# A change to a kernel

A Trainium2 kernel in raw Bass. Each change is traced through the code before it is run; then its result is given, and at the end why.

## The inputs

From the reference program:

~~~python
kernel_name = 'mk_macaron_d2_jaxref_r4_87f14c'
~~~

The reference program's inputs, by name, type and shape:

~~~text
L0_attn_x: float32 [4, 1024, 256]
L0_attn_W_qkv: float32 [768, 256]
L0_attn_W_o: float32 [256, 256]
L0_ffn_W_router: float32 [256, 4]
L0_ffn_W1: float32 [4, 256, 1024]
L0_ffn_b1: float32 [4, 1024]
L0_ffn_Wo: float32 [1024, 256]
L0_ffn_bo: float32 [256]
L0_ffn_ln_gamma: float32 [256]
L0_ffn_ln_beta: float32 [256]
L1_attn_Wqkv: float32 [256, 768]
L1_attn_bqkv: float32 [768]
L1_attn_gamma_q: float32 [256]
L1_attn_beta_q: float32 [256]
L1_attn_gamma_k: float32 [256]
L1_attn_beta_k: float32 [256]
L1_attn_Wo: float32 [256, 256]
L1_attn_bo: float32 [256]
L1_ffn_w_gate: float32 [704, 256]
L1_ffn_w_up: float32 [704, 256]
L1_ffn_w_down: float32 [256, 704]
~~~

## The kernel

This version passes the check below. Parts that the changes do not touch are left out, as marked.

~~~python
from contextlib import ExitStack
from dataclasses import dataclass
import concourse.bass as bass
from concourse import mybir
F32 = mybir.dt.float32
BF16 = mybir.dt.bfloat16
I32 = mybir.dt.int32
U32 = mybir.dt.uint32
ALU = mybir.AluOpType
ACT = mybir.ActivationFunctionType
AX = mybir.AxisListType
P = 128
# ... lines 13 to 29 left out
NEG = -1e30
# ... lines 31 to 78 left out
    for _, order, which, i, tail in sorted(events, key=lambda e: e[:4]):
# ... lines 80 to 89 left out
def reuse(eng, sem, t, per=1, back=2):
# ... lines 91 to 93 left out
    def __init__(self, eng, sem, per, pause=None, tiles=1):
        self.eng, self.sem, self.per, self.pause, self.tiles = eng, sem, per, pause, tiles
# ... lines 96 to 127 left out
def setup_phase(nc, st, sem):
    made = sem("setup_made")
    with nc.Block() as block:
# ... lines 131 to 136 left out
        def _(pool):
# ... lines 138 to 142 left out
            pool.memset(st.hide_k_after_q[:], 0.0).then_inc(made, 1)
# ... lines 144 to 156 left out
            pool.affine_select(out=st.hide_k_after_q[:], in_=st.hide_k_after_q[:], compare_op=ALU.is_ge,
                               fill=NEG, base=0, pattern=[[-1, P]], channel_multiplier=1).then_inc(made, 1)
# ... lines 159 to 175 left out
def route(nc, st, sem, tag, ctx, plan, psT, psY, psA, psL, psFirst, area=None):
    names = ("yturned yevac projected joined moment rooted normed turned evacuated logit choice ranked placed masked "
             "scattered_first scattered halved b1_turned "
             "placing1 table1 placing2 table2 ordered tabled").split()
    (yturned, yevac, projected, joined, moment, rooted, normed, turned, evacuated, logit, choice, ranked, placed, masked,
# ... lines 181 to 191 left out
    sb = lambda n, s, d=F32: ctx.enter_context(nc.sbuf_tensor(tag + n, s, d))
# ... lines 193 to 202 left out
    group_sum, before = sb("group_sum", [P, EXPERTS]), two("before", [P, EXPERTS])
# ... lines 204 to 236 left out
    def vector(dve):
        moment_chain = Chain(dve, moment, MOMENTS, st.pause[:])
# ... lines 239 to 244 left out
        def measure(t, p):
# ... lines 246 to 251 left out
            if g >= 2:
                dve.wait_ge(normed, t - G)
# ... lines 254 to 263 left out
        def norm(t, p):
            i = t // G % 2
            dve.wait_ge(rooted, t // G + 1)
            for j in range(G):
                normalize(dve, XN[:, t + j, :], st.X[:, t + j, :], moments[i][:, j, :], rstd[i][:, j:j + 1]).then_inc(normed, 1)
# ... lines 269 to 305 left out
    def scalar(act):
        def evacuate(t, p):
            act.wait_ge(turned, t + 1)
            reuse(act, logit, t)
            act.activation(xnT[p % 2].rearrange("p k q -> p (k q)"), psT[:, 0:D],
                           ACT.Copy).then_inc(evacuated, 1)
# ... lines 312 to 316 left out
    def gpsimd(pool):
        def root(t, p):
            g = t // G
            i = g % 2
            pool.wait_ge(moment, MOMENTS * (g + 1))
            if g >= 2:
                pool.wait_ge(normed, t - G)
            pool.tensor_tensor(rstd[i][:], moments[i][:, :, 1], st.minus_half[:].broadcast_to([P, G]),
                               ALU.pow).then_inc(rooted, 1)
# ... lines 326 to 331 left out
    def tensor(pe):
# ... lines 333 to 344 left out
        def turn(t, p):
            pe.wait_ge(normed, t + 1)
            reuse(pe, evacuated, t, back=1)
            for k in range(KD):
                mm = pe.transpose(psT[:, k * P:(k + 1) * P], XN[:, t, k * P:(k + 1) * P], st.ident[:])
            mm.then_inc(turned, 1)
        def router(t, p):
            pe.wait_ge(evacuated, t + 1)
# ... lines 353 to 543 left out
def experts(nc, st, sem, tag, ctx, r, psT, psH, psY, fp4=None, ring=TILES, w1=None):
    names = "turned evacuated up set_bias gelu down out rooted normed scaled rowed arrived joined".split()
    (turned, evacuated, up, set_bias, gelu, down, out, rooted, normed, scaled, rowed, arrived, joined) = (sem(tag + n) for n in names)
# ... lines 547 to 555 left out
    sb = lambda n, s, d=F32: ctx.enter_context(nc.sbuf_tensor(tag + n, s, d))
# ... lines 557 to 578 left out
    def sync(sp):
        def load(t, p):
            reuse(sp, turned, t)
# ... lines 582 to 598 left out
    def tensor(pe):
        def turn(t, p):
            pe.wait_ge(x_in[p], 8 * (t - p) + 16)
            reuse(pe, evacuated, t, back=1)
# ... lines 603 to 610 left out
            mm.then_inc(turned, 1)
        def up_proj(t, p, half):
            if half == 0:
                pe.wait_ge(evacuated, t + 1)
# ... lines 615 to 637 left out
    def scalar(act):
        def evacuate(t, p):
            act.wait_ge(turned, t + 1)
            reuse(act, up, t, UP)
            act.activation(xsT[p][:].rearrange("p k q -> p (k q)"), psT[:, 0:D],
                           ACT.Copy).then_inc(evacuated, 1)
# ... lines 644 to 655 left out
    def vector(dve):
# ... lines 657 to 665 left out
        def finish(t, p):
# ... lines 667 to 670 left out
            reuse(dve, rooted, t)
# ... lines 672 to 675 left out
        def norm(t, p):
            dve.wait_ge(rooted, t + 1)
            normalize(dve, y[p][:], y[p][:], moments[p][:], rstd[p][:]).then_inc(normed, 1)
# ... lines 679 to 712 left out
            c.link(dve.tensor_tensor(gap, number, begun, ALU.subtract))
            c.link(dve.scalar_tensor_tensor(out=new, in0=gap, scalar=float(P), in1=new, op0=ALU.mult, op1=ALU.add))
            c.link(dve.tensor_tensor(gap, st.latest[:, :, 0:TILES].rearrange("p e t -> p t e"), begun, ALU.subtract))
            c.done(dve.scalar_tensor_tensor(out=old, in0=gap, scalar=float(P), in1=old, op0=ALU.mult, op1=ALU.add))
        def pick_new(t, p):
            dve.wait_ge(rowed, 16)
            c = place_chain.at(0)
            c.n = 16
            c.link(dve.scalar_tensor_tensor(out=new, in0=new, scalar=-float(P), in1=old, op0=ALU.add,
                                            op1=ALU.subtract))
            c.link(dve.scalar_tensor_tensor(out=gap, in0=begun, scalar=float(P), in1=region, op0=ALU.mult, op1=ALU.add))
            c.link(dve.tensor_tensor(gap, st.place[:].unsqueeze(2).broadcast_to([P, TILES, EXPERTS]), gap, ALU.is_gt))
            c.link(dve.tensor_tensor(new, new, gap, ALU.mult))
            c.done(dve.tensor_tensor(old, old, new, ALU.add))
        def place_results(t, p):
            dve.wait_ge(rowed, 21)
            c = place_chain.at(0)
            c.n = 21
            c.link(dve.tensor_tensor(old, old, region, ALU.subtract))
            c.link(dve.tensor_tensor(old, old, st.onehot[:], ALU.mult))
            c.link(dve.tensor_reduce(rows[:], old, AX.X, ALU.add))
            c.done(dve.scalar_tensor_tensor(out=st.result_row[:], in0=rows[:], scalar=-1.0, in1=st.place[:], op0=ALU.add,
                                            op1=ALU.add))
            c.end()
        places = (find_latest, find_last, add_slots, pick_new, place_results)
        return ([(3, finish), (0, take_bias)] + [(0, quantize_weights)] * (fp4 is not None) +
                [(r.done_at + 1 + i, part, SLOTS) for i, part in enumerate(places)] +
                [(3.75, norm)] + [(3.75, set_spare_rows, SLOTS)] * (fp4 is None))
    def gpsimd(pool):
        chain = Chain(pool, scaled, SCALE)
        def root(t, p):
            pool.wait_ge(out, OUT * (t + 1))
            reuse(pool, normed, t)
            pool.tensor_tensor(rstd[p][:], moments[p][:, 1:2], st.minus_half[:], ALU.pow).then_inc(rooted, 1)
        def scale(t, p):
            c = chain.at(t)
            pool.wait_ge(normed, t + 1)
            if t == 0 and r.halved:
                pool.wait_ge(*r.halved)
            if not isinstance(t, int) or t >= 2:
                pool.wait_ge(stored[p], 8 * (t - p))
            c.link(pool.tensor_tensor(yo[p][:], y[p][:], st.gamma[:], ALU.mult))
            c.done(pool.tensor_tensor(yo[p][:], yo[p][:], st.beta[:], ALU.add))
            c.end()
        return [(3.5, root), (4, scale)]
    def fetch_at(t):
        return max(FIRST_TILES + 7.25 + 0.5 * t, t + 8)
    def gather(pool):
        def fetch(t, p):
            slots = max(t, FIRST_TILES - 1) + EXPERTS
            if t == 0:
                pool.wait_ge(rowed, ROWED)
            pool.wait_ge(stored[0], 16 * ((slots + 1) // 2))
            pool.wait_ge(stored[1], 16 * (slots // 2))
            if t >= ring:
                pool.wait_ge(joined, t - ring + 1)
            pool.indirect_dma_start(st.gathered[:, t % ring, :], None, st.sorted_y[0:slots * P, :],
                                    bass.IndirectOffsetOnAxis(ap=st.result_row[:, t:t + 1], axis=0)
                                    ).then_inc(landed[t // GATHERED % 2], 16)
        def relay(t, p):
            pool.wait_ge(landed[t // GATHERED % 2], 16 * GATHERED * (t // GATHERED // 2 + 1))
            pool.sem_inc(arrived, GATHERED)
        return [(fetch_at, fetch), (lambda t: fetch_at(t + GATHERED - 1) + 1, relay, GATHERED)]
    def load_gelu(act):
        act.activation(gT[0][:, 0, 0:1], st.minus_half[:], ACT.Gelu)
    ends = Store()
    ends.load_gelu = load_gelu
    ends.w1, ends.gT, ends.arrived, ends.joined = w1, gT, arrived, joined
    ends.evacuated, ends.gelu, ends.finished = (evacuated, SLOTS), (gelu, UP * SLOTS), (out, OUT * SLOTS)
    ends.measured_at = lambda t: fetch_at(t + GATHERED - 1) + 1.25
    return Part(SLOTS, 2, sync=sync, tensor=tensor, scalar=scalar, vector=vector, gpsimd=gpsimd), gather, ends
def load_block(sp, st, sq, sk, it, r):
    for side, stack, part in ((0, sq, QROWS[r]), (1, sk, KROWS[r])):
        src = st.qk_parts[part, side, it:it + 1, :, :].rearrange("o (h d) t -> d (o h) t", d=HD)
        sp.dma_start(stack[it % 3][r * HD:(r + 1) * HD, :, :], src).then_inc(st.stacked[it % 3], 16)
def score_pieces():
    pieces = []
    for qt in range(BT):
        for c in range(1 + qt // (BT // 2)):
            n = min(512, (qt + 1) * P - c * 512)
# ... lines 793 to 801 stand in the diff
    if diagonal:
        at = out[:, 0:heads * n].rearrange("p (h k) -> p h k", h=heads)[:, :, n - P:n]
        mm = pe.matmul(at, st.ident_bf[:], st.hide_k_after_q[:].unsqueeze(1).broadcast_to([P, heads, P]),
                       start=False, stop=True, skip_group_check=True)
# ... lines 806 to 816 stand in the diff
    FIRST_BATCH = BT // G
    QBANKS, SBANKS = len(psQ), len(psS)
    pieces = score_pieces()
    stored = [sem(tag + f"stored{c}") for c in range(CH)]
    MOMENTS = 3
    sb = lambda n, s, d=F32: ctx.enter_context(nc.sbuf_tensor(tag + n, s, d))
    stats = [sb(f"stats{i}", [P, G, 6]) for i in (0, 1)]
    moments = [sb(f"moments{i}", [P, G, 2]) for i in (0, 1)]
    rstd = [sb(f"rstd{i}", [P, G]) for i in (0, 1)]
    xnT = [sb(f"xnT{i}", [P, KD, G * P]) for i in (0, 1)]
    hi = [sb(f"hi{i}", [P, G * P], BF16) for i in range(CH)]
    mid = [sb(f"mid{i}", [P, G * P], BF16) for i in range(CH)]
    low = [sb(f"low{i}", [P, G * P], BF16) for i in range(CH)]
    remainder = [sb(f"remainder{i}", [P, G * P]) for i in (0, 1)]
    ring = st.gathered.shape[1]
    def normalize_vector(dve):
        chain = Chain(dve, moment, MOMENTS, st.pause[:])
        def measure(t, p):
            g, i = t // G, t // G % 2
            c = chain.at(g)
            dve.wait_ge(arrived, t + G)
            if g >= 2:
                dve.wait_ge(normed, t - G)
            tiles = st.X[:, t:t + G, :]
            ins = dve.tensor_tensor(tiles, st.gathered[:, t % ring:t % ring + G, :], tiles, ALU.add)
            ins.then_inc(joined, G)
            dve.wait_ge(joined, t + G)
            dve.memset(c.pause, 0.0)
            for j in range(G):
                ins = dve.bn_stats(stats[i][:, j, :], st.X[:, t + j, :])
            c.link(ins)
            dve.memset(c.pause, 0.0)
            for j in range(G):
                ins = dve.bn_aggr(moments[i][:, j, :], stats[i][:, j, :])
            c.link(ins)
            c.done(dve.tensor_scalar(moments[i][:, :, 1], moments[i][:, :, 1], LN_EPS, None, ALU.add))
            c.end()
        def norm(t, p):
            g, i = t // G, t // G % 2
            dve.wait_ge(rooted, g + 1)
            for j in range(G):
                normalize(dve, st.V[:, t + j, :], st.X[:, t + j, :], moments[i][:, j, :],
                          rstd[i][:, j:j + 1]).then_inc(normed, 1)
        return [(measured_at, measure, G), (lambda t: measured_at(t) + 1, norm, G)]
    def normalize_gpsimd(pool):
        def root(t, p):
            g, i = t // G, t // G % 2
            pool.wait_ge(moment, MOMENTS * (g + 1))
            if g >= 2:
                pool.wait_ge(normed, t - G)
            pool.tensor_tensor(rstd[i][:], moments[i][:, :, 1], st.minus_half[:].broadcast_to([P, G]),
                               ALU.pow).then_inc(rooted, 1)
        return [(lambda t: measured_at(t) + 0.5, root, G)]
    chunks = lambda first, stage: [(first + c / CH, lambda g, p, c=c: stage(g, p, c)) for c in range(CH)]
    def vector(dve):
        def take_rest(g, p, c):
            n = g * CH + c
            dve.wait_ge(high, n + 1)
            if n >= 2:
                dve.wait_ge(cut, n - 1)
            if g > 0:
                dve.wait_ge(stored[c], 48 * g)
            dve.tensor_tensor(remainder[c % 2][:], psQ[n % QBANKS], hi[c][:], ALU.subtract).then_inc(rest, 1)
            dve.wait_ge(rest, 2 * n + 1)
            dve.tensor_copy(mid[c][:], remainder[c % 2][:]).then_inc(rest, 1)
        return chunks(1.2, take_rest)
    def gpsimd(pool):
        def parts(g, p, c):
            n = g * CH + c
            pool.wait_ge(rest, 2 * (n + 1))
            if g > 0:
                pool.wait_ge(stored[c], 48 * g)
            pool.tensor_tensor(low[c][:], remainder[c % 2][:], mid[c][:], ALU.subtract).then_inc(cut, 1)
        return chunks(1.25, parts)
    def sync(sp):
        def store(g, p, c):
            sp.wait_ge(cut, g * CH + c + 1)
            side, half = c // KD, c % KD
            for part, src in enumerate((hi, mid, low)):
                dst = st.qk_parts[part, side, (g - p) * 2 + 2 * half:(g - p) * 2 + 2 * half + 2, :,
                                  p * G * P:(p + 1) * G * P]
                sp.dma_start(dst.rearrange("a r t -> (a r) t"), src[c][:]).then_inc(stored[c], 16)
        def load_stacks(g, p, c):
            n = (g - FIRST_BATCH) * CH + c
            if n == 0:
                for s in stored:
                    sp.wait_ge(s, 48 * FIRST_BATCH)
            if 0 <= n < len(QROWS) // 2:
                for r in (2 * n, 2 * n + 1):
                    load_block(sp, st, st.sq, st.sk, 0, r)
            n -= 2 * CH
            if 0 <= n < len(QROWS):
                load_block(sp, st, st.sq, st.sk, 1, n)
        return chunks(1.3, store) + chunks(1.3, load_stacks)
    def tensor(pe):
        def turn(g, p, j):
            n = g * G + j
            pe.wait_ge(normed, n + 1)
            if n >= 1:
                pe.wait_ge(evacuated, n)
            for k in range(KD):
                mm = pe.transpose(psT[:, k * P:(k + 1) * P], st.V[:, n, k * P:(k + 1) * P], st.ident[:])
            mm.then_inc(turned, 1)
        def project(g, p, c):
            n = g * CH + c
            if c == 0:
                pe.wait_ge(evacuated, (g + 1) * G)
            if n == 0:
                pe.wait_ge(st.weights_loaded, 16 * WEIGHT_LOADS)
            if n == QBANKS - 1:
                pe.wait_ge(*free_q)
            if n >= QBANKS:
                pe.wait_ge(rest, 2 * (n - QBANKS) + 1)
            for k in range(KD):
                mm = pe.matmul(psQ[n % QBANKS], st.w_qkv[:, k, c * P:(c + 1) * P], xnT[p][:, k, :],
                               start=k == 0, stop=k == KD - 1)
            mm.then_inc(qk, 1)
            if n >= 1:
                pe.wait_ge(v_out, n)
            for k in range(KD):
                mm = pe.matmul(psV[:, 0:D], xnT[p][:, k, c * P:(c + 1) * P],
                               st.w_qkv[:, k, 2 * D:3 * D], start=k == 0, stop=k == KD - 1)
            mm.then_inc(v_ready, 1)
        return chunks(0, turn) + chunks(1, project)
    def scalar(act):
        def evacuate(g, p, j):
            if j == 0:
                reuse(act, v_ready, g, G)
            act.wait_ge(turned, g * G + j + 1)
            act.activation(xnT[p][:, :, j * P:(j + 1) * P], psT[:, 0:D].rearrange("p (k q) -> p k q", k=KD),
                           ACT.Copy).then_inc(evacuated, 1)
        def take(g, p, c):
            n = g * CH + c
            act.wait_ge(qk, n + 1)
            if g > 0:
                act.wait_ge(stored[c], 48 * g)
            act.activation(hi[c][:], psQ[n % QBANKS], ACT.Copy).then_inc(high, 1)
            act.wait_ge(v_ready, n + 1)
            act.activation(st.V[:, n, :], psV[:, 0:D], ACT.Copy).then_inc(v_out, 1)
        return chunks(0, evacuate) + chunks(1, take)
    def scores_tensor(pe):
        def score(u, p):
            if u == 0:
                pe.wait_ge(st.stacked[0], 192)
                for condition in free_s:
                    pe.wait_ge(*condition)
            if u >= SBANKS:
                pe.wait_ge(reduced, u - SBANKS + 1)
            score_queries(pe, st, psS[u % SBANKS], st.sq[0], st.sk[0], pieces[u]).then_inc(scored, 1)
# ... lines 966 to 971 stand in the diff
    def end(sp):
        for s in stored:
            sp.wait_ge(s, 48 * NG)
    parts = Part(NG, 2, sync=sync, tensor=tensor, scalar=scalar, vector=vector, gpsimd=gpsimd)
    return parts, Part(len(pieces), 1, tensor=scores_tensor, vector=scores_vector), normalize_vector, normalize_gpsimd, end
def first_layer_phase(nc, st, sem):
    RING = 8
    SCORES_AT, SCORES_PACE = 4.8, 0.11
    with ExitStack() as ctx:
        ps = lambda n: ctx.enter_context(nc.psum_tensor("b_" + n, [P, 512], F32))
        T, H0, H1, Y, RT, RY, RA, RL = (ps(n) for n in "T H0 H1 Y RT RY RA RL".split())
        st.gathered = ctx.enter_context(nc.sbuf_tensor("b_gathered", [P, RING, D], F32))
        r = route(nc, st, sem, "r0_", ctx, Plan(first_tiles=12, delay=0, steps=4, hop=3), RT, RY, RA, RL, Y)
        as_weights = lambda stack: stack[:].rearrange("p h t -> p (h t)").bitcast(F32).rearrange("p (k i) -> p k i", k=KD)
        e, gather, ends = experts(nc, st, sem, "e0_", ctx, r, T, [H0, H1], Y, ring=RING,
                                  w1=[as_weights(st.sq[1]), as_weights(st.sk[1])])
        q, scores, normalize_vector, normalize_gpsimd, end = queries_keys_values(
            nc, st, sem, "q_", ctx, RT, [RY[:], RA[:], H0[:]], RL, [T, H1, Y], ends.arrived, ends.joined, ends.measured_at,
            ends.gelu, (ends.evacuated, ends.gelu, ends.finished))
        of = lambda part, engine, start, eng: (start, 1, part.n, part.unroll, part.loop, part.engines[engine](eng))
        tiles = lambda stages: (0, 1, TILES, 4, False, stages)
        Q = SLOTS + 1
        between = lambda engine, eng: (Q + SCORES_AT, SCORES_PACE, scores.n, 1, False, scores.engines[engine](eng))
        block = ctx.enter_context(nc.Block())
        @block.sync
        def _(sp):
            r.sync(sp)
            interleave(sp, of(e, "sync", 0, sp), of(q, "sync", Q, sp))
            end(sp)
        @block.tensor
        def _(pe):
            interleave(pe, of(e, "tensor", 0, pe), *r.tensor(pe), of(q, "tensor", Q, pe), between("tensor", pe))
        @block.scalar
        def _(act):
            ends.load_gelu(act)
            interleave(act, of(e, "scalar", 0, act), *r.scalar(act), of(q, "scalar", Q, act))
        @block.vector
        def _(dve):
            interleave(dve, of(e, "vector", 0, dve), *r.vector(dve), of(q, "vector", Q, dve),
                       tiles(normalize_vector(dve)), between("vector", dve))
        @block.gpsimd
        def _(pool):
            interleave(pool, of(e, "gpsimd", 0, pool), *r.gpsimd(pool), of(q, "gpsimd", Q, pool),
                       tiles(gather(pool)), tiles(normalize_gpsimd(pool)))
def attention_phase(nc, st, sem, tag):
    names = "s_filled s_drained e_filled e_drained maxed weighted o_out inverted v_set padded cleared spared".split()
    (s_filled, s_drained, e_filled, e_drained, maxed, weighted, o_out, inverted, v_set, padded, cleared, spared) = (sem(tag + n) for n in names)
    stacked = st.stacked
    max_in = [sem(tag + f"max_in{i}") for i in range(3)]
    KROW = SROWS + 2
    MAX = 4
    RING = 3
    LEAD = 9
    LAG = 3
    HALF = BT // 2
    s_pieces = score_pieces()
    e_pieces = []
    for kt in range(BT):
        for c in range(kt // HALF, 2):
            n = (c + 1) * 512 - max(kt * P, c * 512)
            e_pieces += [(kt, c, n, h, 512 // n) for h in range(0, HG, 512 // n)] if n != 384 else \
                        [(kt, c, n, h, 1) for h in range(HG)]
    S, E = len(s_pieces), len(e_pieces)
    assert S == E
    last_diagonal = [max(j for j, piece in enumerate(e_pieces) if piece[:2] == (kt, kt // HALF)) for kt in range(BT)]
    last_e = [max(j for j, piece in enumerate(e_pieces) if piece[0] == kt) for kt in range(BT)]
    turn_slot = S - 1 - LEAD + 3
    def order(it):
        if it < 0:
            yield "max", 0, 0
            for u in range(LEAD):
                yield "s", 1, u
            return
        for j in range(E if it < ITS else 8):
            if it < ITS:
                yield "e", it, j
            u = (it + 1) * S + LEAD + j
            if u < ITS * S and it < ITS:
                yield "s", u // S, u % S
            if j == turn_slot and it + 1 < ITS:
# ... lines 1052 to 1071 left out
    with ExitStack() as ctx:
        sb = lambda n, s, d=F32: ctx.enter_context(nc.sbuf_tensor(tag + n, s, d))
        ps = lambda n, s, d=F32: ctx.enter_context(nc.psum_tensor(tag + n, s, d))
        sq, sk = (first + [sb(f"{n}2", [P, HG, SEQ], BF16)] for n, first in (("sq", st.sq), ("sk", st.sk)))
        va = [sb(f"va{i}", [P, BT, HG, 32]) for i in (0, 1)]
        part_max = st.part_max
# ... lines 1078 to 1086 left out
        block = ctx.enter_context(nc.Block())
# ... lines 1088 to 1135 left out
        def _(pe):
# ... lines 1137 to 1146 left out
            def score_e(it, j):
                kt, c, n, h0, heads = e_pieces[j]
# ... lines 1149 to 1157 left out
                for i in range(heads):
                    mm = pe.matmul(out[:, i * n:(i + 1) * n],
                                   sk[it % 3][0:KROW, h0 + i, kt * P:(kt + 1) * P],
                                   sq[it % 3][0:KROW, h0 + i, q0:q0 + n],
# ... lines 1162 to 1201 left out
        def _(dve):
# ... lines 1203 to 1208 left out
            def close_max(it):
# ... lines 1210 to 1213 left out
                c.link(dve.tensor_tensor(part_max[:, 0, :, HALF:], part_max[:, 0, :, HALF:],
                                         part_max[:, 1, :, HALF:], ALU.max))
                c.link(dve.tensor_scalar(neg_max[:], part_max[:, 0, :, :], -1.0, None, ALU.mult))
# ... lines 1217 to 1247 left out
        def _(act):
            def exps(it, j):
                kt, c, n, h0, heads = e_pieces[j]
# ... lines 1251 to 1257 left out
                act.activation(PT[kt % 2][:, h0:h0 + heads, q0:q0 + n],
                               psE[e % RING][:, 0:heads * n].rearrange("p (h q) -> p h q", h=heads), ACT.Exp,
# ... lines 1260 to 1291 left out
class Fp4Weights:
    STEPS = 9
    def __init__(self, nc, st, ctx):
        self.st, self.loaded = st, st.fp4_loaded
        sb = lambda n, s, d=F32: ctx.enter_context(nc.sbuf_tensor("fw_" + n, s, d))
        self.raw = [sb("gate", [P, KF, D]), sb("up", [P, KF, D]), sb("down", [P, KD, KF * P])]
        self.whole, self.rest = FI // P, FI % P
        self.pieces = [(i, r, None) for i in (0, 1) for r in range(KF)]
        self.pieces += [(2, r, c) for r in range(KD) for c in range(KF // KD)]
    def load(self, sp):
        st, raw, whole = self.st, self.raw, self.whole
        for w, src in ((raw[0], st.w_gate_in), (raw[1], st.w_up_in)):
            sp.dma_start(w[:, 0:whole, :], src[0:whole * P, :].rearrange("(r p) d -> p r d", p=P)).then_inc(self.loaded, 16)
            sp.dma_start(w[0:self.rest, whole, :], src[whole * P:FI, :]).then_inc(self.loaded, 16)
        sp.dma_start(raw[2][:, :, 0:FI], st.w_down_in.rearrange("(r p) f -> p r f", p=P)).then_inc(self.loaded, 16)
    def allocate(self, nc, sem, ctx):
        sb = lambda n, s, d=F32: ctx.enter_context(nc.sbuf_tensor("fw_" + n, s, d))
        self.quant, self.turned, self.out, self.cleared = (sem("fw_" + n) for n in ("quant", "turned", "out", "cleared"))
# ... lines 1310 to 1314 left out
    def clear(self, dve):
        raw, rest, whole = self.raw, self.rest, self.whole
        dve.memset(raw[0][rest:P, whole, :], 0.0)
        dve.memset(raw[1][rest:P, whole, :], 0.0)
# ... lines 1319 to 1332 left out
    def turn(self, pe, n, ps):
# ... lines 1334 to 1337 left out
        mm.then_inc(self.turned, 1)
    def put(self, act, n, ps):
        i, r, c = self.pieces[n]
        act.wait_ge(self.turned, n + 1)
# ... lines 1342 to 1348 left out
class FeedForwardBuffers:
    def __init__(self, nc, st, ctx):
        sb = lambda n, s, d=F32: ctx.enter_context(nc.sbuf_tensor("ff_" + n, s, d))
# ... lines 1352 to 1371 left out
def feed_forward(st, sem, tag, work, psT, psGate, psUp, psH, psY, ready, free, joined=None, result=None):
    names = ("moment rooted shifted normed normq xdone turned evacuated gated upped silu multiplied hquant hdone "
             "hturned hevac down added padded xmag hmag").split()
    (moment, rooted, shifted, normed, normq, xdone, turned, evacuated, gated, upped, silu, multiplied, hquant, hdone,
# ... lines 1376 to 1390 left out
    def vector(dve):
        moment_chain = Chain(dve, moment, MOMENTS, st.pause[:], tiles=2)
# ... lines 1393 to 1399 left out
        def measure(t, p):
            c, i = moment_chain.at(t), p // 2
            reuse(dve, normed, t, back=4)
# ... lines 1403 to 1411 left out
        def divide_x(t, p):
            c, i = x_chain.at(t), p // 2
            dve.wait_ge(normed, t + 2)
# ... lines 1415 to 1442 left out
    def gpsimd(pool):
        x_chain = Chain(pool, xdone, XD, tiles=2)
        h_chain = Chain(pool, hdone, HD2)
        def root(t, p):
            i = p // 2
            pool.wait_ge(moment, MOMENTS * (t + 2))
            reuse(pool, normed, t, back=4)
            pool.tensor_tensor(rstd[i][:], moments[i][:, :, 1], st.minus_half[:].broadcast_to([P, 2]),
                               ALU.pow).then_inc(rooted, 2)
            pool.wait_ge(rooted, t + 2)
# ... lines 1453 to 1455 left out
        def finish_x(t, p):
            c, i = x_chain.at(t), p // 2
            pool.wait_ge(normq, NORMQ * (t + 2))
            reuse(pool, turned, t, back=4)
# ... lines 1460 to 1472 left out
    def scalar(act):
        def norm(t, p):
# ... lines 1475 to 1477 left out
            for j in (0, 1):
                act.activation(xn[i][:, j * D:(j + 1) * D], st.X[:, t + j if j else t, :], ACT.Identity,
                               bias=shift[i][:, j:j + 1], scale=rstd[i][:, j:j + 1]).then_inc(normed, 1)
# ... lines 1481 to 1486 left out
        def evacuate(t, p):
            act.wait_ge(turned, t + 1)
            reuse(act, upped, t)
            act.activation(xqT[p % 2][:].rearrange("p k q -> p (k q)"), psT[:, 0:D], ACT.Copy).then_inc(evacuated, 1)
# ... lines 1491 to 1499 left out
    def tensor(pe):
# ... lines 1501 to 1503 left out
        def turn(t, p):
            first(t, "turn")
            pe.wait_ge(xdone, XD * (t - p % 2 + 2))
            reuse(pe, evacuated, t, back=1)
            for k in range(KD):
                mm = pe.transpose(psT[:, k * P:(k + 1) * P], xq[p // 2][:, p % 2, k * P:(k + 1) * P], st.ident[:])
            mm.then_inc(turned, 1)
# ... lines 1511 to 1515 left out
        def gate_proj(t, p):
            pe.wait_ge(evacuated, t + 1)
# ... lines 1518 to 1543 left out
    ends.evacuated, ends.silu, ends.divided, ends.hevac, ends.added = ((evacuated, TILES), (silu, TILES),
# ... lines 1545 to 1548 left out
    for row, src in ((st.lin_bias[:], st.lin_b_in), (st.lin_gamma[:], st.lin_gk_in),
                     (st.lin_beta[:], st.lin_bk_in), (st.lin_bo[:], st.lin_bo_in)):
# ... lines 1551 to 1563 left out
def linear_attention(nc, st, sem, tag, ctx, w1, gT, psA, psT, psQ, psO, psS, ready, free, joined):
    names = ("moment rooted normed turned evacuated qk_made v_made biased rooted2 scaled affine squared_k kturned "
             "kevac pairs copied cleared weighed updated stated o_out o_turned divided yturned yevac out added "
             "shifted set_v set_s halves").split()
    (moment, rooted, normed, turned, evacuated, qk_made, v_made, biased, rooted2, scaled, affine, squared_k, kturned,
# ... lines 1569 to 1576 left out
    sb = lambda n, s, d=F32: ctx.enter_context(nc.sbuf_tensor(tag + n, s, d))
    two = lambda n, s, d=F32: [sb(f"{n}{i}", s, d) for i in (0, 1)]
    flat = lambda a: a[:].rearrange("p a b -> p (a b)")
    def pair_of(area, at, *shape):
        n = shape[0] * shape[1] * (shape[2] if len(shape) > 2 else 1)
        cut = [area[:, at + i * n:at + (i + 1) * n] for i in (0, 1)]
        if shape[0] == 1:
            return cut
        names = "a b c"[:2 * len(shape) - 1]
        return [c.rearrange(f"p ({names}) -> p {names}", **dict(zip("abc", shape))) for c in cut]
    stats, moments, rstd = two("stats", [P, 2, 6]), two("moments", [P, 2, 2]), two("rstd", [P, 2])
    stats2, moments2, rstd2 = two("stats2", [P, 2, 6]), two("moments2", [P, 2, 2]), two("rstd2", [P, 2])
    V = st.V[:].rearrange("p t d -> p (t d)")
    at = pair_of(V, 0, ROWG, 512)
    vv = pair_of(V, 4096, HEADS, W) + pair_of(V, 5120, HEADS, W)
    qk, qn = pair_of(V, 6144, 2, D), pair_of(V, 7168, 2, D)
# ... lines 1593 to 1596 left out
    row = sb("row", [P, 1], I32)
# ... lines 1598 to 1606 left out
    def gpsimd(pool):
# ... lines 1608 to 1621 left out
        def root(t, p):
            pool.wait_ge(moment, MOMENTS * (t + 2))
            reuse(pool, normed, t, back=4)
            pool.tensor_tensor(rstd[p // 2][:], moments[p // 2][:, :, 1], st.minus_half[:].broadcast_to([P, 2]),
                               ALU.pow).then_inc(rooted, 2)
        def shift(t, p):
            pool.wait_ge(normed, t - p % 2 + 2)
# ... lines 1629 to 1648 left out
    def vector(dve):
        moment_chain = Chain(dve, moment, MOMENTS, st.pause[:], tiles=2)
# ... lines 1651 to 1665 left out
        def measure(t, p):
            c, i = moment_chain.at(t), p // 2
            dve.wait_ge(ready, t + 2)
            reuse(dve, rooted, t, back=4)
            take_moments_of_pair(dve, c, st.X, t, stats[i], moments[i], LN_EPS)
            c.end()
        def norm(t, p):
            i = p // 2
            dve.wait_ge(rooted, t + 2)
            reuse(dve, turned, t, back=3)
            for j in (0, 1):
                normalize(dve, xn[i][:, j, :], st.X[:, t + j if j else t, :], moments[i][:, j, :],
                          rstd[i][:, j:j + 1]).then_inc(normed, 1)
        def scale_qk(t, p):
# ... lines 1680 to 1685 left out
            for a in (0, 1):
                c.done(normalize(dve, qn[p % 2][:, a, :], qk[p % 2][:, a, :], moments2[p % 2][:, a, :],
                                 rstd2[p % 2][:, a:a + 1]))
            c.end()
        def bias_qkv(t, p):
# ... lines 1691 to 1693 left out
            c.done(dve.tensor_tensor(qk[p % 2].rearrange("p a d -> p (a d)"), psQ, st.lin_bias[:, 0:2 * D],
# ... lines 1695 to 1702 left out
            for a in (0, 1):
                ins = dve.bn_stats(stats2[p % 2][:, a, :], qk[p % 2][:, a, :])
# ... lines 1705 to 1740 left out
    def scalar(act):
        def evacuate(t, p):
            act.wait_ge(turned, t + 1)
            reuse(act, v_made, t)
            act.activation(xnT[p % 2].rearrange("p k q -> p (k q)"), psX[:, 0:D], ACT.Copy).then_inc(evacuated, 1)
# ... lines 1746 to 1778 left out
    def tensor(pe):
# ... lines 1780 to 1782 left out
        def pair(t, p):
            first(t, "pair")
            pe.wait_ge(kevac, KEVAC * (t + 1))
            pe.wait_ge(evacuated, min(t + 3, TILES))
# ... lines 1787 to 1798 left out
        def project_qk(t, p):
# ... lines 1800 to 1802 left out
            pe.wait_ge(evacuated, t + 1)
# ... lines 1804 to 1808 left out
        def turn(t, p):
            first(t, "turn")
            pe.wait_ge(normed, t + 1)
            if t >= 1:
                pe.wait_ge(evacuated, t)
# ... lines 1814 to 1817 left out
            mm.then_inc(turned, 1)
# ... lines 1819 to 1879 left out
        def update(t, p):
# ... lines 1881 to 1884 left out
            for c in range(KD):
                for rg in range(ROWG):
                    h0 = head(c, rg, 0)
                    mm = pe.matmul(psS[32 * rg:32 * rg + 32, c * SW:(c + 1) * SW],
                                   ker[p % 2][:, c * P + 32 * rg:c * P + 32 * rg + 32],
                                   vv[p][:, h0:h0 + 2, 0:HD + 1], start=t % BT == 0 and c == 0, stop=True,
# ... lines 1891 to 1906 left out
def second_layer_phase(nc, st, sem, result):
    FF, LIN, LAST = SLOTS - 4.75, SLOTS + 29.75, SLOTS + 63
    st.lin_loaded = sem("lin_loaded")
    with ExitStack() as ctx:
        ps = lambda n, w: ctx.enter_context(nc.psum_tensor("s_" + n, [P, w], F32))
# ... lines 1912 to 1917 left out
        free = {"turn": ends.evacuated, "up": ends.gelu, "down": ends.finished, "pad": (st.fp4.turned, len(st.fp4.pieces))}
        f, _, fends = feed_forward(st, sem, "f0_", work, T, R0, HH, R1, Y, ends.arrived, free, joined=ends.joined)
        free = {"turn": fends.silu, "project_qk": fends.divided, "pair": fends.hevac, "weigh": fends.added,
                "update": fends.evacuated}
# ... lines 1922 to 1926 left out
        rest = lambda engine, eng: (of(f, engine, FF, eng), of(l, engine, LIN, eng), of(g, engine, LAST, eng))
        block = ctx.enter_context(nc.Block())
# ... lines 1929 to 1935 left out
        def _(pe):
            interleave(pe, of(e, "tensor", 0, pe), *r.tensor(pe), *rest("tensor", pe))
        @block.scalar
        def _(act):
            ends.load_gelu(act)
            interleave(act, of(e, "scalar", 0, act), *r.scalar(act), *rest("scalar", act))
        @block.vector
        def _(dve):
            interleave(dve, of(e, "vector", 0, dve), *r.vector(dve), *rest("vector", dve))
        @block.gpsimd
        def _(pool):
            interleave(pool, of(e, "gpsimd", 0, pool), *r.gpsimd(pool), (0, 1, TILES, 4, False, gather(pool)),
                       *rest("gpsimd", pool))
def build(nc, ins, out):
    st = Store()
    st.x_in = ins["x_in"]
    st.router_in = ins["router_in"]
    st.w1_in = ins["w1_in"]
    st.b1_in = ins["b1_in"]
    st.wo_moe_in = ins["wo_moe_in"]
    st.bo_in = ins["bo_in"]
    st.gamma_in = ins["gamma_in"]
    st.beta_in = ins["beta_in"]
    st.qkv_in = ins["qkv_in"]
    st.wo_attn_in = ins["wo_attn_in"]
    st.w_gate_in = ins["w_gate_in"]
    st.w_up_in = ins["w_up_in"]
    st.w_down_in = ins["w_down_in"]
    st.lin_qkv_in = ins["lin_qkv_in"]
    st.lin_b_in = ins["lin_b_in"]
    st.lin_gq_in = ins["lin_gq_in"]
    st.lin_bq_in = ins["lin_bq_in"]
    st.lin_gk_in = ins["lin_gk_in"]
    st.lin_bk_in = ins["lin_bk_in"]
    st.lin_wo_in = ins["lin_wo_in"]
    st.lin_bo_in = ins["lin_bo_in"]
    def run(phase, *args):
        own = []
        def sem(name):
            own.append(nc.alloc_semaphore(name))
            return own[-1]
        phase(nc, st, sem, *args)
        nc.clear_and_free_semaphores(own)
        nc.all_engine_barrier()
    st.sorted_x = nc.dram_tensor("sorted_x", [EXPERTS * REGION, D], F32, kind="Internal").ap()
    st.sorted_y = nc.dram_tensor("sorted_y", [SLOTS * P, D], F32, kind="Internal").ap()
    st.qk_parts = nc.dram_tensor("qk_parts", [3, 2, ITS, HG * HD, SEQ], BF16, kind="Internal").ap()
    with ExitStack() as ctx:
        def sb(name, shape, dt=F32):
            return ctx.enter_context(nc.sbuf_tensor(name, shape, dt))
        st.X = sb("X", [P, TILES, D])
        st.ident = sb("ident", [P, P])
        st.ident_bf = sb("ident_bf", [P, P], BF16)
        st.ones = sb("ones", [P, P])
        st.ones_bf = sb("ones_bf", [P, P], BF16)
        st.upper_bf = sb("upper_bf", [P, P], BF16)
        st.hide_k_after_q = sb("hide_k_after_q", [P, P], BF16)
        st.zeros = sb("zeros", [P, D])
        st.minus_half = sb("minus_half", [P, 1])
        st.half = sb("half", [P, 1])
        st.pause = sb("pause", [P, 1])
        st.w_router = sb("w_router", [P, KD, EXPERTS])
        st.slot = sb("slot", [P, TILES], U32)
        st.result_row = sb("result_row", [P, TILES], U32)
        st.place, st.count = sb("place", [P, TILES]), sb("count", [P, EXPERTS])
        st.onehot = sb("onehot", [P, TILES, EXPERTS], BF16)
        st.begun = sb("begun", [P, 2, TILES, EXPERTS])
        st.latest = sb("latest", [P, EXPERTS, 1 + TILES])
        st.apart_i, st.number_i = sb("apart", [P, P], I32), sb("number", [P, 1], I32)
        st.any_bf, st.upto_bf, st.ahead_bf = (sb(n, [P, P], BF16) for n in ("any", "upto", "ahead"))
        st.expert_col, st.region_col = sb("expert_col", [P, 1]), sb("region_col", [P, 1])
        st.expert_of = sb("expert_of", [P, 2, SLOTS], I32)
        st.row_of = sb("row_of", [P, 2, SLOTS], I32)
        whole = lambda name, *shape: (sb(name + "_i", [P, *shape], I32), sb(name + "_f", [P, *shape]))
        st.slot_i, st.slot_f = whole("slot_number", SLOTS)
        st.late_i, st.late_f = whole("late", 4, EXPERTS)
        st.region_i, st.region_f = whole("region", 4, EXPERTS)
        st.router_loaded = nc.alloc_semaphore("router_loaded")
        st.weights_loaded = nc.alloc_semaphore("weights_loaded")
        st.b1_loaded, st.zeros_stored, st.rows_loaded, st.wo_loaded = (
            nc.alloc_semaphore(n) for n in ("b1_loaded", "zeros_stored", "rows_loaded", "wo_loaded"))
        st.fp4_loaded = nc.alloc_semaphore("fp4_loaded")
        st.x_loaded = [nc.alloc_semaphore(f"x_loaded{q}") for q in range(8)]
        st.bo_moe = sb("bo_moe", [P, D])
        st.gamma = sb("gamma", [P, D])
        st.beta = sb("beta", [P, D])
        st.w_qkv = sb("w_qkv", [P, KD, 3 * D])
        st.wo_attn = sb("wo_attn", [P, KD, D])
        st.wo_moe = sb("wo_moe", [P, KI, D])
        st.b1_rows = sb("b1_rows", [EXPERTS * KI, P])
        st.b1T = sb("b1T", [P, EXPERTS * KI])
        run(setup_phase)
# ... lines 2028 to 2033 stand in the diff
            run(first_layer_phase)
            run(attention_phase, "a_")
        st.w_gate = sb("w_gate", [P, KD, FI])
        st.w_up = sb("w_up", [P, KD, FI])
        st.w_down = sb("w_down", [P, KF, D])
        st.fp4 = Fp4Weights(nc, st, ctx)
        st.lin_w = sb("lin_w", [P, KD, 3 * D])
        st.lin_wo = sb("lin_wo", [P, KD, D])
        st.lin_bias = sb("lin_bias", [P, 3 * D])
        st.lin_gamma = sb("lin_gamma", [P, D])
        st.lin_beta = sb("lin_beta", [P, D])
        st.lin_gamma_col = sb("lin_gamma_col", [P, 2, KD])
        st.lin_beta_col = sb("lin_beta_col", [P, 2, KD])
        st.lin_bo = sb("lin_bo", [P, D])
        st.gathered = st.V
        run(second_layer_phase, out)
def kernel(**inputs):
    import numpy as np
    import concourse.bacc as bacc
    from concourse import mybir as _mybir
    from concourse.bass_utils import run_bass_kernel_spmd as run
    a = {k: np.asarray(v) for k, v in inputs.items()}
    wo = np.zeros((HEADS, 32, D), np.float32)
    wo[:, :HD, :] = a["L0_attn_W_o"].T.reshape(HEADS, HD, D)
    arrays = {
        "x_in": a["L0_attn_x"].reshape(TOKENS, D),
        "router_in": a["L0_ffn_W_router"],
        "w1_in": a["L0_ffn_W1"].reshape(EXPERTS * D, INNER),
        "b1_in": a["L0_ffn_b1"].reshape(EXPERTS * INNER),
        "wo_moe_in": a["L0_ffn_Wo"],
        "bo_in": a["L0_ffn_bo"],
        "gamma_in": a["L0_ffn_ln_gamma"],
        "beta_in": a["L0_ffn_ln_beta"],
        "qkv_in": a["L0_attn_W_qkv"].T,
        "wo_attn_in": wo.reshape(HEADS * 32, D),
        "w_gate_in": a["L1_ffn_w_gate"],
        "w_up_in": a["L1_ffn_w_up"],
        "w_down_in": a["L1_ffn_w_down"],
        "lin_qkv_in": a["L1_attn_Wqkv"],
        "lin_b_in": a["L1_attn_bqkv"],
        "lin_gq_in": a["L1_attn_gamma_q"],
        "lin_bq_in": a["L1_attn_beta_q"],
        "lin_gk_in": a["L1_attn_gamma_k"],
        "lin_bk_in": a["L1_attn_beta_k"],
        "lin_wo_in": a["L1_attn_Wo"],
        "lin_bo_in": a["L1_attn_bo"],
    }
    arrays = {k: np.ascontiguousarray(v) for k, v in arrays.items()}
    nc = bacc.Bacc("TRN2", target_bir_lowering=False, num_devices=1)
    ins = {k: nc.dram_tensor(k, v.shape, _mybir.dt.from_np(v.dtype), kind="ExternalInput").ap()
           for k, v in arrays.items()}
    out = nc.dram_tensor("out", (TOKENS, D), _mybir.dt.float32, kind="ExternalOutput").ap()
    build(nc, ins, out)
    r = run(nc, [arrays], core_ids=[0])
    return r.results[0]["out"].reshape(BATCH, SEQ, D)
~~~

## The check

Each version is built for the chip and then run in the instruction-level simulator with its race detector on. The run must end, and the outputs must be finite and agree with the reference within bounds. A version can fail by a data race, a semaphore race, a deadlock, NaN or inf, wrong values, a read of memory that it has not written, or a refusal by the build. The simulator fills memory that was never written with NaN and refuses most reads of bytes that still belong to an earlier tile.

## Change 1, to the kernel above

~~~diff
--- before.py
+++ after.py
@@ -793,9 +793,12 @@
             pieces += [(qt, c, n, h, 512 // n) for h in range(0, HG, 512 // n)] if n != 384 else \
                       [(qt, c, n, h, 1) for h in range(HG)]
     return pieces
+def hidden_by_vector(piece):
+    qt, c, n, h0, heads = piece
+    return heads == 1 and c * 512 + n == (qt + 1) * P
 def score_queries(pe, st, out, sq, sk, piece):
     qt, c, n, h0, heads = piece
-    diagonal = c * 512 + n == (qt + 1) * P
+    diagonal = c * 512 + n == (qt + 1) * P and not hidden_by_vector(piece)
     for i in range(heads):
         mm = pe.matmul(out[:, i * n:(i + 1) * n], sq[0:SROWS, h0 + i, qt * P:(qt + 1) * P],
                        sk[0:SROWS, h0 + i, c * 512:c * 512 + n], start=i == 0, stop=not diagonal, skip_group_check=True)
@@ -806,11 +809,14 @@
     return mm
 def row_maxima(dve, st, scores, piece):
     qt, c, n, h0, heads = piece
+    if hidden_by_vector(piece):
+        return dve.tensor_tensor_reduce(scores[:, 0:n], scores[:, 0:n], st.hide_row[:, 512 - n:], 1.0, NEG, ALU.add,
+                                        ALU.max, st.part_max[:, c, h0, qt:qt + 1])
     return dve.tensor_reduce(st.part_max[:, c, h0:h0 + heads, qt],
                              scores[:, 0:heads * n].rearrange("p (h k) -> p h k", h=heads), AX.X, ALU.max)
 def queries_keys_values(nc, st, sem, tag, ctx, psT, psQ, psV, psS, arrived, joined, measured_at, free_q, free_s):
-    names = "moment rooted normed turned evacuated qk high rest cut v v_out scored reduced".split()
-    moment, rooted, normed, turned, evacuated, qk, high, rest, cut, v_ready, v_out, scored, reduced = (sem(tag + n) for n in names)
+    names = "moment rooted normed turned evacuated qk high rest cut v v_out scored reduced hiding".split()
+    moment, rooted, normed, turned, evacuated, qk, high, rest, cut, v_ready, v_out, scored, reduced, hiding = (sem(tag + n) for n in names)
     G = 4
     NG = TILES // G
     CH = 2 * D // P
@@ -966,6 +972,10 @@
         return [(0, score)]
     def scores_vector(dve):
         def reduce(u, p):
+            if u == 0:
+                dve.memset(st.hide_row[:, 0:512 - P], 0.0).then_inc(hiding, 1)
+                dve.tensor_copy(st.hide_row[:, 512 - P:512], st.hide_k_after_q[:]).then_inc(hiding, 1)
+                dve.wait_ge(hiding, 2)
             dve.wait_ge(scored, u + 1)
             row_maxima(dve, st, psS[u % SBANKS], pieces[u]).then_inc(reduced, 1)
         return [(0.5, reduce)]
@@ -2028,6 +2038,7 @@
         st.stacked = [nc.alloc_semaphore(f"stacked{i}") for i in range(3)]
         st.V = sb("V", [P, TILES, D])
         with ExitStack() as stacks:
+            st.hide_row = stacks.enter_context(nc.sbuf_tensor("hide_row", [P, 512], F32))
             st.sq, st.sk = ([stacks.enter_context(nc.sbuf_tensor(f"{n}{i}", [P, HG, SEQ], BF16)) for i in (0, 1)]
                             for n in ("sq", "sk"))
             st.part_max = stacks.enter_context(nc.sbuf_tensor("part_max", [P, 2, HG, BT], F32))
~~~

### Trace

**Step 1. The hunks in order.**
- New `hidden_by_vector(piece)`: true for `heads == 1` and `c * 512 + n == (qt + 1) * P`.
- `score_queries`: `diagonal` becomes false for those pieces, so their mask matmul goes and `stop` moves to the score matmul.
- `row_maxima`: those pieces use `tensor_tensor_reduce`, which writes `scores[:, 0:n]` in PSUM, reads `st.hide_row[:, 512 - n:]`, and writes `st.part_max[:, c, h0, qt:qt+1]`.
- `queries_keys_values`: one more semaphore, `hiding`.
- `scores_vector.reduce`: at `u == 0`, a memset and a `tensor_copy` into `st.hide_row`, then a wait for 2.
- `build`: `hide_row`, [P, 512] F32, enters `stacks` before `sq`/`sk`.

**Step 2. Which pieces change.** Sizes first: `st.V` flattened holds 8192 columns (`qn` starts at 7168 and takes two areas of 2·D). `KD = 2` fits D = 256 and TILES = 32. The store pattern `"a r t -> (a r) t"` with two `a` gives HG·HD = 64. `HALF = BT // 2` blocks cover 512 columns, so BT = 8.
- qt = 0, c = 0: n = 128, HG = 4, heads = 4, diagonal, unchanged.
- qt = 1: n = 256, heads = 2, unchanged.
- qt = 2: n = 384, heads = 1, 384 = 3·128, now hidden by Vector.
- qt = 3: n = 512, heads = 512 // 512 = 1, 512 = 4·128, now hidden by Vector.
- qt = 4, c = 0: n = min(512, 640) = 512, heads 1, 512 ≠ 640, so neither diagonal nor hidden. c = 1: n = 128, heads 4, PE mask.
- qt = 6, c = 1: n = 384, 512 + 384 = 896 = 7·128, hidden. qt = 7, c = 1: 1024 = 8·128, hidden.
The two predicates split the diagonal pieces exactly: none is masked twice or missed by these two functions.

**Step 3. Is the mask aligned?** `hide_row` has zeros in 0:384 and the mask in 384:512. For n = 384 the slice is columns 128:512, 384 wide: 256 zeros, then the mask over scores 256:384. The old matmul wrote at `n - P:n` = 256:384, the same place. For n = 512 the slice begins at 0 and the mask covers 384:512. The rows of the mask are queries: `affine_select` keeps p − k ≥ 0 and fills NEG elsewhere, and scores have queries on partitions (`sq` stationary). The old product was ident.T @ mask, which is the same matrix. The bf16 value widens exactly to fp32.

**Step 4. The PE group.** With heads = 1, `i == 0` gives `start=True` and `stop=not diagonal` = True. It is a complete group on one bank. `mm` is still the score matmul, so `.then_inc(scored, 1)` sits on the last writer. For qt = 1 the second head still has start=False, and the mask matmul with start=False follows as before; nothing there moved.

**Step 5. Operands of the new instruction.** `scores` is F32 PSUM of at most 512 columns, one bank. One input is PSUM, the other SBUF, so the Trainium skill's PSUM page, which allows a Vector instruction at most one PSUM tensor input, is kept. The PSUM output is fp32, a 4-byte dtype, as that page requires for writes. Only one SBUF tensor input exists, so no quadrant mismatch arises. The accumulator target `part_max[:, c, h0, qt:qt+1]` is [P, 1] fp32. The arguments 1.0, NEG, add, max read as scale, initial value, elementwise op, reduction op: max(NEG, score + mask). Key 0 is visible to every query in c = 0, and in c = 1 row 0 of the diagonal block still sees key qt·128, so a finite real maximum exists. The Trainium skill does not say how this builder orders the positional arguments; the order used is consistent with its values.

**Step 6. In-place write.** Output and in0 are identical access patterns in PSUM. The two-port modes that split a pattern need both source and destination in SBUF, so elements go in one order and each is read before its own write. Does anything reread the altered scores? In the first layer `psS[u % SBANKS]` is read only by `row_maxima`. The exponentials use `psE`, filled separately by `score_e`.

**Step 7. Who follows on that bank?** SBANKS = 3: [T, H1, Y]. At u = 3 PE waits `reduced` ≥ 1, then overwrites bank 0 with start=True. At a middle u = 10 it waits for 8, meaning reductions 0 to 7; bank 10 % 3 = 1 was last used by u = 7. `reduced` sits on the instruction that now also writes the bank, so the write is ended too. `first_mm` overwrites whatever Vector left. For u = 0 to 2 `free_s` has been awaited by PE, and Vector waits `scored` before touching the bank. The first hidden piece is u = 1 + 2 = 3 (one piece for qt = 0, two for qt = 1), on bank T, after `scored` ≥ 4.

**Step 8. `hide_row` before first read.** At u = 0 the memset writes 0:384 and the copy 384:512; these are disjoint, so the missing order between them does not matter. Each increments `hiding` by 1, then `dve.wait_ge(hiding, 2)`: only both finished give 2. `st.hide_k_after_q` was written in `setup_phase`, followed by `all_engine_barrier`. The scores part has loop False, so u is a Python integer and the `if` runs once at build. The first read is at u = 3, past the wait.

**Step 9. The attention phase.** Its calls to `score_queries` and `row_maxima` lie in lines left out. It runs inside `stacks`, hence `hide_row` is still allocated and `run`'s barrier separates it from the writes. If it calls the pair with the same piece, both predicates agree. `close_max` reads `part_max` after waits on unprinted lines or, for `it` = 0, after `run`'s barrier; the accumulator write belongs to the same instruction as the completion increment, as the previous reduction's output did.

**Step 10. Stale maxima.** Each piece writes a `part_max` column for (c, h0, qt), the single head that heads = 1 names. Old slice `h0:h0+1, qt` hit the same byte. No column loses its writer.

**Step 11. Semaphores.** Names and targets both go from 13 to 14, in the same order, with `hiding` last. It is cleared with the phase's others after its only wait has passed.

**Step 12. Space.** `hide_row` costs 2048 bytes per partition in both phases of `stacks`. X and V take 32 KiB each and four stacks 32 KiB. Several buffers of `experts`, `route` and attention are left out, so the total cannot be formed.

**Step 13. Weighing.** No fault appears. The riskiest access is the in-place PSUM write by Vector; `pe.wait_ge(reduced, u - SBANKS + 1)` closes it against the next matmul in the first layer. The remaining risks are a builder rule on `tensor_tensor_reduce` and the 2 KiB of space, both toward a refusal. The forecast is a pass.

Verdict before the run: it passes the check (chance of passing: 77 in 100).

### Result

The version passed the check. It also gave the right result on a Trainium2 chip.

## Why change 1 passed

A near version failed with a data race:

~~~text
RaceCondition: Single-core race (core 0)
WRITE(unread) without proper synchronization with prior op WRITE(unread) which is DVE instruction #767, but this WRITE is only synchronized with DVE instructions through #761.
Prior Instruction I-6739 : DVE TENSOR_TENSOR_REDUCE_ADD_MAX wait:S[q_scored]>=5 out=[dt.float32@unread_set:[[512, 128], [1, 384]], dt.float32@part_max_set+10:[[64, 128], [1, 1]]] in=[dt.float32@b_H1_set:[[512, 128], [1, 384]], dt.float32@hide_row_set+128:[[512, 128], [1, 384]], -1000000000000000000000000000000, 1] isa_opcode=174 verify=True op_name=TENSOR_TENSOR_REDUCE_ADD_MAX rd1_en=True subdim=0 shape=CustomDveShape.TTSS imm2=0.0 row=1 perf_max=0 stateful=False 
[cut]
~~~

From that version to this one:

~~~diff
--- before.py
+++ after.py
@@ -811,5 +811,5 @@
     qt, c, n, h0, heads = piece
     if hidden_by_vector(piece):
-        return dve.tensor_tensor_reduce(st.unread[:, 0:n], scores[:, 0:n], st.hide_row[:, 512 - n:], 1.0, NEG, ALU.add,
+        return dve.tensor_tensor_reduce(scores[:, 0:n], scores[:, 0:n], st.hide_row[:, 512 - n:], 1.0, NEG, ALU.add,
                                         ALU.max, st.part_max[:, c, h0, qt:qt + 1])
     return dve.tensor_reduce(st.part_max[:, c, h0:h0 + heads, qt],
@@ -2039,5 +2039,5 @@
         st.V = sb("V", [P, TILES, D])
         with ExitStack() as stacks:
-            st.unread, st.hide_row = (stacks.enter_context(nc.sbuf_tensor(n, [P, 512], F32)) for n in ("unread", "hide_row"))
+            st.hide_row = stacks.enter_context(nc.sbuf_tensor("hide_row", [P, 512], F32))
             st.sq, st.sk = ([stacks.enter_context(nc.sbuf_tensor(f"{n}{i}", [P, HG, SEQ], BF16)) for i in (0, 1)]
                             for n in ("sq", "sk"))
~~~

The new instruction must write its full elementwise output somewhere. The near version used one scratch, `st.unread[:, 0:n]`, for every hidden piece. Its prior write waits `q_scored>=5`, so u = 4, on `b_H1` (4 % 3 = 1). Offset `part_max_set+10` is c = 0, head 1, qt = 2.

The later write is cut from the message; likely it is u = 5. There `scored` ≥ 6 proves a matmul that waited for `reduced` ≥ 3, so it covers only reductions 0 to 2. Reductions 3 and 4 both wrote `unread`, and this handshake alone covers neither. The message names only reduction 4 as unsynchronised; whether another Vector wait had covered reduction 3 by then is not shown.

Here the output is `scores[:, 0:n]`, the piece's own bank. Reductions 3, 4 and 5 use T, H1 and Y. Bank H1 returns at u = 7: PE runs `pe.wait_ge(reduced, u - SBANKS + 1)` = 5, which covers u = 4, and Vector then runs `dve.wait_ge(scored, u + 1)` = 8. The existing bank handshake therefore also orders the new writes.

The deciding rule, from the message, is that two DVE writes to the same bytes need synchronisation even on one queue. The Trainium skill's Vector page warns only of same-engine read-after-write without a semaphore. Nothing printed reads `unread`, so wrong values from that race are not shown; the near version on a chip is not run.

The trace in hindsight. The forecast was right. Step 7 decided it: the `scored`/`reduced` handshake on three banks covers the new PSUM write. The step argued mainly from PE's next matmul and did not spell out the write-after-write between Vector reductions that the near version breaks, but the same two waits close it. Step 9 rested on left-out attention lines, and step 12 could not form the space total; the pass settles both for this check. Step 5's reading of the argument order is supported too: the message prints the operation `TENSOR_TENSOR_REDUCE_ADD_MAX` with the values -1e30 and 1, though it does not label their roles, and the outputs of this version are right. The chip run supports the in-place PSUM write of step 6.

To carry over. When a reduction is replaced by an instruction that also writes an elementwise output, check who orders successive writes of that output: a shared scratch needs a wait or an explicit drain that covers its earlier write, while the piece's own PSUM bank can inherit the producer and consumer waits already on it.
